# A change to a kernel

A Trainium2 kernel in raw Bass. Each change is traced through the code before it is run; then its result is given, and at the end why.

## The inputs

From the reference program:

~~~python
kernel_name = 'mk_sandwich_d1_jaxref_r8_7b3f67'
_drawn_inputs = setup_inputs
def setup_inputs(seed: int=0):
    np.random.seed(seed)
    _w = jnp.asarray
    def _L0_attn_setup():
        import jax, jax.numpy as jnp
        import numpy as np
        B, S, D, H, HD = (2, 256, 128, 16, 64)
        key = jax.random.key(seed)
        ks = jax.random.split(key, 5)
        sc = 1.0 / np.sqrt(D)
        return {'x': jax.random.normal(ks[0], (B, S, D), jnp.float32), 'Wq': jax.random.normal(ks[1], (D, H, HD), jnp.float32) * sc, 'bq': jnp.zeros((H, HD), jnp.float32), 'Wk': jax.random.normal(ks[2], (D, H, HD), jnp.float32) * sc, 'bk': jnp.zeros((H, HD), jnp.float32), 'Wv': jax.random.normal(ks[3], (D, H, HD), jnp.float32) * sc, 'bv': jnp.zeros((H, HD), jnp.float32), 'Wo': jax.random.normal(ks[4], (H, HD, D), jnp.float32) * (1.0 / np.sqrt(H * HD)), 'bo': jnp.zeros((D,), jnp.float32)}
    _L0_attn_in = _L0_attn_setup()
    def _L0_ffn_setup():
        import jax, jax.numpy as jnp
        import numpy as np
        D_MODEL, D_FF, RANK = (128, 512, 32)
        B, S = (4, 512)
        key = jax.random.key(seed)
        ks = jax.random.split(key, 7)
        return {'x': jax.random.normal(ks[0], (B, S, D_MODEL), dtype=jnp.float32), 'U1': jax.random.normal(ks[1], (D_MODEL, RANK), dtype=jnp.float32) * 0.02, 'V1': jax.random.normal(ks[2], (RANK, D_FF), dtype=jnp.float32) * 0.02, 'b1': jnp.zeros((D_FF,), dtype=jnp.float32), 'U2': jax.random.normal(ks[3], (D_FF, RANK), dtype=jnp.float32) * 0.02, 'V2': jax.random.normal(ks[4], (RANK, D_MODEL), dtype=jnp.float32) * 0.02, 'b2': jnp.zeros((D_MODEL,), dtype=jnp.float32)}
    _L0_ffn_in = _L0_ffn_setup()
    _d = {'L0_attn_x': _L0_attn_in['x'], 'L0_attn_Wq': _L0_attn_in['Wq'], 'L0_attn_bq': _L0_attn_in['bq'], 'L0_attn_Wk': _L0_attn_in['Wk'], 'L0_attn_bk': _L0_attn_in['bk'], 'L0_attn_Wv': _L0_attn_in['Wv'], 'L0_attn_bv': _L0_attn_in['bv'], 'L0_attn_Wo': _L0_attn_in['Wo'], 'L0_attn_bo': _L0_attn_in['bo'], 'L0_ffn_U1': _L0_ffn_in['U1'], 'L0_ffn_V1': _L0_ffn_in['V1'], 'L0_ffn_b1': _L0_ffn_in['b1'], 'L0_ffn_U2': _L0_ffn_in['U2'], 'L0_ffn_V2': _L0_ffn_in['V2'], 'L0_ffn_b2': _L0_ffn_in['b2']}
    _x0 = _d['L0_attn_x']
    _d['L0_attn_x'] = jax.random.normal(jax.random.fold_in(jax.random.key(seed), 1), (2, 2048, 128), dtype=_x0.dtype)
    del _x0
    return _d
def setup_inputs(seed=0):
    import zlib
    import numpy as np
    out = dict(_drawn_inputs(seed))
    spreads = {'L0_attn_bq': (0.0, 0.269),
     'L0_attn_bk': (0.0, 0.8),
     'L0_attn_bv': (0.0, 0.1),
     'L0_attn_bo': (0.0, 0.1),
     'L0_ffn_b1': (0.0, 0.408),
     'L0_ffn_b2': (0.0, 0.1)}
    factors = {'L0_ffn_U1': 8.0, 'L0_ffn_V1': 8.0, 'L0_ffn_U2': 3.36, 'L0_ffn_V2': 2.795}
    for name, (base, spread) in spreads.items():
        noise = np.random.default_rng([zlib.crc32(name.encode()), seed]).standard_normal(out[name].shape)
        drawn = base * np.exp(spread * noise) if base else spread * noise
        out[name] = jnp.asarray(drawn.astype(out[name].dtype))
    for name, factor in factors.items():
        out[name] = (out[name] * factor).astype(out[name].dtype)
    return out
~~~

## The kernel

This version passes the check below. Parts that the changes do not touch are left out, as marked.

~~~python
import concourse.bass as bass
from concourse import mybir
from contextlib import ExitStack
F32 = mybir.dt.float32
F32R = mybir.dt.float32r
ALU = mybir.AluOpType
ACT = mybir.ActivationFunctionType
AX = mybir.AxisListType
P = 128
B, S, D = 2, 2048, 128
H, HD = 16, 64
FF, RANK = 512, 32
EPS = 1e-5
PAIRS = H // 2
T = S // P
CH = 512
NC = S // CH
TC = CH // P
STEPS = NC * T
PRING = 4
SCALE = float(HD) ** -0.5
SCORE_N = 2 * STEPS
PV_N = STEPS
MAXN = 2 * TC * NC * NC
SUM_N = NC * (T // 2 - 1)
KQ_N = 2 * NC
KQ_DMA_N = 6 * 16 * NC // 2
M_DMA_N = 2 * 16 * NC // 2
W_DMA_N = 6 * 16 // B
WO_DMA_N = 16 // B
UNIT_COUNTS = sorted({SCORE_N, PV_N, MAXN, SUM_N, KQ_N, KQ_DMA_N, M_DMA_N, NC, W_DMA_N, WO_DMA_N})
K_AT = [0, 1, 2, 3]
V_AT = [8, 12, 18, 20]
Q_AT = [4, 16, 30, 44]
PAIRS_OF_MAX = TC * NC * NC
MAX_FIRST = 6
def max_step(r):
    return MAX_FIRST + r * (STEPS - MAX_FIRST) // PAIRS_OF_MAX
M_LAG = 3
M_AT = [max_step(TC * NC * (c + 1) - 1) + M_LAG for c in range(NC)]
M_LATE = M_AT[-1] - STEPS
def prep_order():
    ops = [(K_AT[c], "K", c) for c in range(NC)] + [(V_AT[c], "V", c) for c in range(NC)]
    ops += [(Q_AT[c], "Q", c) for c in range(NC)] + [(M_AT[c], "M", c) for c in range(NC - 1)]
    return sorted(ops)
PREP = prep_order()
def build(nc, x, Wq, bq, Wk, bk, Wv, bv, Wo, bo, U1, V1, b1, U2, V2, b2, out):
# ... lines 48 to 57 left out
    with ctx:
        def sb(name, shape, dt=F32):
            return ctx.enter_context(nc.sbuf_tensor(name, shape, dt))
        def sem(name):
            return ctx.enter_context(nc.semaphore(name))
# ... lines 63 to 75 left out
        kq_f32 = sb("kq_f32", [P, 2, CH])
        k_hi = sb("k_hi", [P, 2, CH], F32R)
        k_lo = sb("k_lo", [P, 2, CH], F32R)
        q_hi = sb("q_hi", [P, 2, CH], F32R)
        q_lo = sb("q_lo", [P, 2, CH], F32R)
        probs = sb("probs", [P, PRING, 2, CH])
        sum_even = sb("sum_even", [P, 2, CH])
        sum_odd = sb("sum_odd", [P, 2, CH])
        sum_all = sb("sum_all", [P, 2, CH])
        denom = sb("denom", [P, CH])
        o_norm = sb("o_norm", [P, CH])
        max_part = sb("max_part", [P, 2, 2 * TC, NC])
        neg_max = sb("neg_max", [P, 2, 2 * TC])
        max_rows = sb("max_rows", [2 * TC, 2, P], F32R)
        ln_stats = sb("ln_stats", [P, 2, TC, 6])
        ln_mv = sb("ln_mv", [P, 2, TC, 2])
        ln_rstd = sb("ln_rstd", [P, 2, TC])
        ln_var = sb("ln_var", [P, 2, TC])
        minus_half = sb("minus_half", [P, TC])
        def bank(name):
            return ctx.enter_context(nc.psum_tensor(name, [P, CH], F32))
        score_ps = [bank(f"score_ps{h}") for h in range(2)]
        max_ps = [bank(f"max_ps{h}") for h in range(2)]
        o_ps = [bank(f"o_ps{n}") for n in range(2)]
        proj_ps = bank("proj_ps")
        tail_ps = bank("tail_ps")
        names = """half_ready eps_added const_ready x_in0 x_in1 stats_done mv_done rstd_done xn_done xnT_ps_ready xnT_done y_init
            w_in wo_in k_ps q_ps v_ps m_ps kq_evac kq_hi_done kq_split v_done
            m_evac k_dma0 k_dma1 q_dma0 q_dma1 m_dma0 m_dma1 ones_row
            score_ready exp_done pv_done sum_even_done sum_odd_done sum_all_done
            denom_ps_ready denom_done o_norm_done wo_ps_ready y_done max_ready max_done neg_max_done""".split()
        s = {n: sem(n) for n in names}
        k_dma, q_dma, m_dma = ([s[f"{n}_dma{j}"] for j in range(2)] for n in "kqm")
        class Pair:
            def __init__(self, eng, number, base, spare, shift=0):
                self.eng, self.number, self.base, self.spare, self.shift = eng, number, base, spare, shift
            def __add__(self, n):
                return Pair(self.eng, self.number, self.base, self.spare, self.shift + n)
            def __sub__(self, n):
                return self + -n
        def at(unit, per_unit, n):
            i, b = unit
            n += b * per_unit
            if isinstance(i, int):
                return i * B * per_unit + n
            n += i.shift * B * per_unit
            if n == 0:
                return i.base[per_unit]
            spare = i.spare.pop(0)
            i.spare.append(spare)
            i.eng.reg_add(spare, i.base[per_unit], n)
            return spare
        def number(i):
            return i if isinstance(i, int) else i.number + i.shift
        def is_first(unit):
            return isinstance(unit[0], int) and unit == (0, 0)
        def following(unit):
            i, b = unit
            return (i, 1) if b == 0 else (i + 1, 0)
        def proj_free(pe, v, kind, c, prev):
            if prev is None:
                return
            k, pc, pv = prev
            if k in "KQ":
                pe.wait_ge(s["kq_evac"], at(pv, KQ_N, pc + 1 + (NC if k == "Q" else 0)))
            elif k == "V":
                pe.wait_ge(s["v_done"], at(pv, NC, pc + 1))
            else:
                pe.wait_ge(s["m_evac"], at(pv, NC, pc + 1))
        class Pe:
            def __init__(self, pe):
                self.pe = pe
            def project(self, v, kind, c, prev):
                pe, b = self.pe, v[1]
                proj_free(pe, v, kind, c, prev)
                cols = slice(b * S + c * CH, b * S + (c + 1) * CH)
                if kind == "K":
                    if c == 0:
                        pe.wait_ge(s["w_in"], at((v[0], 0), W_DMA_N, 6 * 16))
                    nc.tensor.matmul(proj_ps[:], w_qkv[:, 1, :], xnT[:, cols],
                                     start=True, stop=True).then_inc(s["k_ps"], 1)
                elif kind == "Q":
                    nc.tensor.matmul(proj_ps[:], w_qkv[:, 0, :], xnT[:, cols],
                                     start=True, stop=True).then_inc(s["q_ps"], 1)
                elif kind == "V":
                    for t in range(TC):
                        at0 = b * S + c * CH + t * P
                        last = nc.tensor.matmul(proj_ps[:, t * P:(t + 1) * P], xnT[:, at0:at0 + P],
                                                w_qkv[:, 2, :], start=True, stop=True)
                    last.then_inc(s["v_ps"], 1)
                else:
                    pe.wait_ge(s["neg_max_done"], at(v, NC, c + 1))
                    nc.tensor.matmul(proj_ps[0:2 * TC, 0:P], neg_max[:, c % 2, :], ident[:],
                                     start=True, stop=True).then_inc(s["m_ps"], 1)
# ... lines 170 to 216 left out
            def denominators(self, u, c):
                pe = self.pe
                pe.wait_ge(s["sum_all_done"], at(u, NC, c + 1))
                if not (is_first(u) and c == 0):
                    pe.wait_ge(s["y_done"], at(u, NC, c))
                for h in range(2):
                    last = nc.tensor.matmul(tail_ps[h * HD:(h + 1) * HD, :], ones[:], sum_all[:, h, :],
                                            start=True, stop=True)
                last.then_inc(s["denom_ps_ready"], 1)
            def out_projection(self, u, c):
                pe = self.pe
                pe.wait_ge(s["o_norm_done"], at(u, NC, c + 1))
                if c == 0 and u[1] == 0:
                    pe.wait_ge(s["wo_in"], at(u, WO_DMA_N, 16))
                for t in range(TC):
                    last = nc.tensor.matmul(tail_ps[:, t * D:(t + 1) * D], o_norm[:, t * P:(t + 1) * P],
                                            w_o[:], start=True, stop=True)
                last.then_inc(s["wo_ps_ready"], 1)
            def prepare_alone(self, v):
                prev = None
                for _, kind, c in PREP:
# ... lines 238 to 241 left out
                    if kind == "Q":
                        for r in range(TC * NC * c, TC * NC * (c + 1)):
                            self.max_pair(v, r)
                        if c < NC - 1:
                            self.project(v, "M", c, prev)
                            prev = ("M", c, v)
            def unit(self, u, before, last=False):
                v = following(u)
                prev = (PREP[-1][1], PREP[-1][2], u) if before is not None else ("Q", NC - 1, u)
# ... lines 251 to 268 left out
                        for r in range(PAIRS_OF_MAX):
                            if max_step(r) == st:
                                self.max_pair(v, r)
                    if st == M_LATE:
                        self.project(u, "M", NC - 1, prev)
                        prev = ("M", NC - 1, u)
        SUM_AT, DENOM_AT, NORM_AT, WO_AT, Y_AT = 2, 3, 4, 7, 8
        def act_evac(act, v, kind, c):
            if kind in "KQ":
                n = c + (NC if kind == "Q" else 0)
                act.wait_ge(s["k_ps" if kind == "K" else "q_ps"], at(v, NC, c + 1))
                if not (is_first(v) and n < 2):
                    act.wait_ge(s["kq_split"], at(v, KQ_N, n - 1))
                j = 1 if kind == "K" else 0
                hi = k_hi if kind == "K" else q_hi
                if not (is_first(v) and c < 2):
                    dma = k_dma if kind == "K" else q_dma
                    act.wait_ge(dma[c % 2], at(v, KQ_DMA_N, 6 * 16 * (c // 2)))
                    if kind == "Q":
                        act.wait_ge(s["max_ready"], at(v, MAXN, 2 * TC * NC * (c - 1)))
                nc.scalar.activation(hi[:, c % 2, :], proj_ps[:], ACT.Identity,
                                     bias=b_qk[:, j:j + 1]).then_inc(s["kq_hi_done"], 1)
                nc.scalar.activation(kq_f32[:, n % 2, :], proj_ps[:], ACT.Identity,
                                     bias=b_qk[:, j:j + 1]).then_inc(s["kq_evac"], 1)
            elif kind == "M":
                act.wait_ge(s["m_ps"], at(v, NC, c + 1))
                if not (is_first(v) and c < 2):
                    act.wait_ge(m_dma[c % 2], at(v, M_DMA_N, 2 * 16 * (c // 2)))
                nc.scalar.activation(max_rows[:, c % 2, :], proj_ps[0:2 * TC, 0:P],
                                     ACT.Copy).then_inc(s["m_evac"], 1)
        def act_unit(act, u, before, last=False):
            v = following(u)
            for st in range(STEPS):
                for h in range(2):
                    act.wait_ge(s["score_ready"], at(u, SCORE_N, 2 * st + h + 1))
                    if h == 0 and not (is_first(u) and st < PRING):
                        act.wait_ge(s["pv_done"], at(u, PV_N, st - PRING + 1))
                        if st >= PRING or before is not None:
                            w, ws = (u, st - PRING) if st >= PRING else (before, st - PRING + STEPS)
                            wc, wk = ws // T, ws % T
                            if wk % 2 == 0:
                                act.wait_ge(s["sum_even_done"], at(w, SUM_N, wc * (T // 2 - 1) + max(wk // 2, 1)))
                            else:
                                act.wait_ge(s["sum_odd_done"], at(w, SUM_N, wc * (T // 2 - 1) + max(wk // 2, 1)))
                    nc.scalar.activation(probs[:, st % PRING, h, :], score_ps[h][:], ACT.Exp,
                                         scale=SCALE).then_inc(s["exp_done"], 1)
                if not last:
                    for at_step, kind, pc in PREP:
                        if at_step == st:
                            act_evac(act, v, kind, pc)
                if st == M_LATE:
                    act_evac(act, u, "M", NC - 1)
        def dve_max(dve, v, r):
            for h in range(2):
                c, qt, kc = r // (TC * NC), r // NC % TC, r % NC
                dve.wait_ge(s["max_ready"], at(v, MAXN, 2 * r + h + 1))
                if qt == 0 and kc == 0 and h == 0 and not (is_first(v) and c < 2):
                    dve.wait_ge(s["neg_max_done"], at(v, NC, c - 1))
                nc.vector.reduce_max(max_part[:, c % 2, h * TC + qt, kc:kc + 1], max_ps[h][:],
                                     AX.X).then_inc(s["max_done"], 1)
        def dve_neg_max(dve, v, c):
            dve.wait_ge(s["max_done"], at(v, MAXN, 2 * TC * NC * (c + 1)))
            if not (is_first(v) and c < 2):
                dve.wait_ge(s["m_ps"], at(v, NC, c - 1))
            nc.vector.tensor_reduce(neg_max[:, c % 2, :], max_part[:, c % 2, :, :], AX.X, ALU.max,
                                    negate=True).then_inc(s["neg_max_done"], 1)
        def dve_v(dve, v, c, before_v):
            b = v[1]
            dve.wait_ge(s["v_ps"], at(v, NC, c + 1))
            if c == 0 and before_v is not None:
                dve.wait_ge(s["pv_done"], at(before_v, PV_N, PV_N))
            nc.vector.tensor_tensor(v_sb[b][:, c * TC:(c + 1) * TC, :],
                                    proj_ps[:].rearrange("p (t n) -> p t n", t=TC),
                                    b_v[:].unsqueeze(1).to_broadcast([P, TC, P]), ALU.add).then_inc(s["v_done"], 1)
        def dve_tail(dve, u, c, kt):
            if kt == SUM_AT:
                dve.wait_ge(s["sum_even_done"], at(u, SUM_N, (c + 1) * (T // 2 - 1)))
                dve.wait_ge(s["sum_odd_done"], at(u, SUM_N, (c + 1) * (T // 2 - 1)))
                if not (is_first(u) and c == 0):
                    dve.wait_ge(s["denom_ps_ready"], at(u, NC, c))
                nc.vector.tensor_tensor(sum_all[:], sum_even[:], sum_odd[:], ALU.add).then_inc(s["sum_all_done"], 1)
            if kt == NORM_AT:
                dve.wait_ge(s["denom_ps_ready"], at(u, NC, c + 1))
                nc.vector.reciprocal(denom[:], tail_ps[:]).then_inc(s["denom_done"], 1)
                dve.wait_ge(s["denom_done"], at(u, NC, c + 1))
                dve.wait_ge(s["pv_done"], at(u, PV_N, (c + 1) * T))
                if not (is_first(u) and c == 0):
                    dve.wait_ge(s["wo_ps_ready"], at(u, NC, c))
                nc.vector.tensor_tensor(o_norm[:], o_ps[c % 2][:], denom[:], ALU.mult).then_inc(s["o_norm_done"], 1)
            if kt == Y_AT:
                b = u[1]
                dve.wait_ge(s["wo_ps_ready"], at(u, NC, c + 1))
                part = y_acc[:, b * T + c * TC:b * T + (c + 1) * TC, :]
                nc.vector.tensor_tensor(part, tail_ps[:].rearrange("p (t n) -> p t n", t=TC), part,
                                        ALU.add).then_inc(s["y_done"], 1)
        def dve_even(dve, u, st):
            c, kt = st // T, st % T
            n = c * (T // 2 - 1) + kt // 2
            dve.wait_ge(s["exp_done"], at(u, SCORE_N, 2 * st + 2))
            if kt == 2:
                if not (is_first(u) and c == 0):
                    dve.wait_ge(s["sum_all_done"], at(u, NC, c))
                a = probs[:, (st - 2) % PRING, :, :]
            else:
                dve.wait_ge(s["sum_even_done"], at(u, SUM_N, n - 1))
                a = sum_even[:]
            nc.vector.tensor_tensor(sum_even[:], a, probs[:, st % PRING, :, :], ALU.add).then_inc(s["sum_even_done"], 1)
        def dve_unit(dve, u, before, last=False):
            v = following(u)
            for st in range(STEPS):
                c, kt = st // T, st % T
                if not last:
                    for r in range(PAIRS_OF_MAX):
                        if max_step(r) == st:
                            dve_max(dve, v, r)
                    for at_step, kind, pc in PREP:
                        if kind == "V" and at_step == st:
                            dve_v(dve, v, pc, before)
                        if kind == "M" and at_step - 1 == st:
                            dve_neg_max(dve, v, pc)
                if st == M_LATE - 1:
                    dve_neg_max(dve, u, NC - 1)
                if kt in (SUM_AT, NORM_AT, Y_AT):
                    done = (u, c - 1) if c else (before, NC - 1)
                    if done[0] is not None:
                        dve_tail(dve, *done, kt)
                if (kt - 1) % 2 == 0 and kt - 1 >= 2:
                    dve_even(dve, u, st - 1)
        def pool_split(pool, v, kind, c):
            n = c + (NC if kind == "Q" else 0)
            hi, lo = (k_hi, k_lo) if kind == "K" else (q_hi, q_lo)
            pool.wait_ge(s["kq_evac"], at(v, KQ_N, n + 1))
            nc.gpsimd.tensor_tensor(lo[:, c % 2, :], kq_f32[:, n % 2, :], hi[:, c % 2, :].bitcast(F32),
                                    ALU.subtract).then_inc(s["kq_split"], 1)
        def pool_odd(pool, u, st):
            c, kt = st // T, st % T
            n = c * (T // 2 - 1) + kt // 2
            pool.wait_ge(s["exp_done"], at(u, SCORE_N, 2 * st + 2))
            if kt == 3:
                if not (is_first(u) and c == 0):
                    pool.wait_ge(s["sum_all_done"], at(u, NC, c))
                a = probs[:, (st - 2) % PRING, :, :]
            else:
                pool.wait_ge(s["sum_odd_done"], at(u, SUM_N, n - 1))
                a = sum_odd[:]
            nc.gpsimd.tensor_tensor(sum_odd[:], a, probs[:, st % PRING, :, :], ALU.add).then_inc(s["sum_odd_done"], 1)
        def pool_unit(pool, u, before, last=False):
            v = following(u)
            for st in range(STEPS):
                kt = st % T
                if not last:
                    for at_step, kind, pc in PREP:
                        if kind in "KQ" and at_step == st:
                            pool_split(pool, v, kind, pc)
                if kt % 2 == 1 and kt >= 3:
                    pool_odd(pool, u, st)
        def sp_weights(sp, i):
            for dst, src in ((w_qkv[:, 0, :], wq_v[i]), (w_qkv[:, 1, :], wk_v[i]), (w_qkv[:, 2, :], wv_v[i]),
                             (b_qk[:, 0:1], bq_v[i].unsqueeze(1)), (b_qk[:, 1:2], bk_v[i].unsqueeze(1)),
                             (b_v[:], bv_v[i].partition_broadcast(P))):
                sp.dma_start(dst, src).then_inc(s["w_in"], 16)
        def sp_k(sp, v, c, free_after=None):
            b = v[1]
            split, read = at(v, KQ_N, c + 1), free_after and at(free_after, SCORE_N, 0)
            sp.wait_ge(s["kq_split"], split)
            if free_after is not None:
                sp.wait_ge(s["score_ready"], read)
            cols, j = slice(c * CH, (c + 1) * CH), c % 2
            for h in range(2):
                rows = slice(h * HD, (h + 1) * HD)
                sp.dma_start(k_dup[b][0:HD, h, cols].bitcast(F32), k_hi[rows, j, :].bitcast(F32)).then_inc(k_dma[j], 16)
                sp.dma_start(k_dup[b][HD:P, h, cols].bitcast(F32), k_hi[rows, j, :].bitcast(F32)).then_inc(k_dma[j], 16)
                sp.dma_start(k_low[b][0:HD, h, cols].bitcast(F32), k_lo[rows, j, :].bitcast(F32)).then_inc(k_dma[j], 16)
        def sp_q(sp, v, c, u):
            split, read = at(v, KQ_N, NC + c + 1), u and at(u, SCORE_N, 2 * T * (c + 1))
            sp.wait_ge(s["kq_split"], split)
            if u is not None:
                sp.wait_ge(s["score_ready"], read)
            cols, j = slice(c * CH, (c + 1) * CH), c % 2
            for h in range(2):
                rows = slice(h * HD, (h + 1) * HD)
                sp.dma_start(q_split[0:HD, h, cols].bitcast(F32), q_hi[rows, j, :].bitcast(F32)).then_inc(q_dma[j], 16)
                sp.dma_start(q_split[HD:P, h, cols].bitcast(F32), q_lo[rows, j, :].bitcast(F32)).then_inc(q_dma[j], 16)
                sp.dma_start(q_max[0:HD, h, cols].bitcast(F32), q_hi[rows, j, :].bitcast(F32)).then_inc(q_dma[j], 16)
        def sp_m(sp, v, c):
            sp.wait_ge(s["m_evac"], at(v, NC, c + 1))
            for h in range(2):
                dst = q_max[HD:HD + 1, h, c * CH:(c + 1) * CH].bitcast(F32).rearrange("o (t n) -> o t n", t=TC)
                sp.dma_start(dst, max_rows[h * TC:(h + 1) * TC, c % 2, :].bitcast(F32)).then_inc(m_dma[c % 2], 16)
        def sp_unit(sp, u, before, last=False):
            v = following(u)
            if last:
                sp_m(sp, u, NC - 1)
                return
            sp_k(sp, v, 0, free_after=None if before is None else u)
            sp_k(sp, v, 1)
            sp_m(sp, u, NC - 1)
            sp_k(sp, v, 2)
            sp_k(sp, v, 3)
            if u[1] == 0 and before is not None:
                sp.wait_ge(s["wo_ps_ready"], at(u, NC, 0))
                sp.dma_start(w_o[:], wo_v[number(u[0])]).then_inc(s["wo_in"], 16)
            for c in range(NC):
                if c == NC - 1 and u[1] == 0:
                    projected, evacuated, v_done = at(v, NC, NC), at(v, KQ_N, KQ_N), at(v, NC, NC)
                    sp.wait_ge(s["q_ps"], projected)
                    sp.wait_ge(s["kq_evac"], evacuated)
                    sp.wait_ge(s["v_done"], v_done)
                    if not isinstance(u[0], int) or u[0] < PAIRS - 1:
                        sp_weights(sp, number(u[0]) + 1)
                sp_q(sp, v, c, u)
                if c < NC - 1:
                    sp_m(sp, v, c)
        def units(name, eng, unit_fn):
            unit_fn(eng, (0, 0), None)
            unit_fn(eng, (0, 1), (0, 0))
            base = {n: eng.alloc_register(f"{name}_after_{n}") for n in UNIT_COUNTS}
            spare = [eng.alloc_register(f"{name}_wait_value{k}") for k in range(4)]
            for n, r in base.items():
                eng.reg_mov(r, B * n)
            with eng.Fori(1, PAIRS - 1) as number:
                i = Pair(eng, number, base, spare)
                unit_fn(eng, (i, 0), (i - 1, 1))
                unit_fn(eng, (i, 1), (i, 0))
                for n, r in base.items():
                    eng.reg_add(r, r, B * n)
            n = PAIRS - 1
            unit_fn(eng, (n, 0), (n - 1, 1))
            unit_fn(eng, (n, 1), (n, 0), last=True)
        NG = B * NC
# ... lines 499 to 508 left out
        b1c = probs[:, 2, 1, RANK:RANK + FF // P]
        u2 = probs[:, 2, 1, P:2 * P].rearrange("p (f r) -> p f r", f=FF // P)
        v2 = probs[0:RANK, 3, 0, 0:D]
        b2r = probs[:, 3, 1, 0:D]
        hT = v_sb[0][:].rearrange("p t n -> p (t n)").rearrange("p (f n) -> p f n", f=FF // P)
        x1 = v_sb[1][:].rearrange("p t n -> p (t n)").rearrange("p (r t d) -> p r t d", r=4, t=TC)
        xnT2 = [sum_even[:, j, :] for j in range(2)]
        pT = [sum_odd[0:RANK, j, :] for j in range(2)]
        qT = [sum_all[0:RANK, j, :] for j in range(2)]
        z = [kq_f32[:, j, :].rearrange("p (t d) -> p t d", t=TC) for j in range(2)]
        block = ctx.enter_context(nc.Block())
        @block.sync
        def _(sp):
            for g in range(NG):
# ... lines 523 to 525 left out
                if g == 1:
                    sp_weights(sp, 0)
                    sp.dma_start(w_o[:], wo_v[0]).then_inc(s["wo_in"], 16)
                    sp.dma_start(y_acc[:, 0, :], bo.partition_broadcast(P)).then_inc(s["y_init"], 16)
            first = (0, 0)
            for c in range(NC):
# ... lines 532 to 537 left out
            u = (PAIRS - 1, B - 1)
            sp.wait_ge(s["pv_done"], at(u, PV_N, PV_N))
            sp.wait_ge(s["sum_all_done"], at(u, NC, NC))
            for dst, src in ((u1, U1), (v1, V1), (b1c, b1.rearrange("(f p) -> p f", p=P)),
                             (u2, U2.rearrange("(f p) r -> p f r", p=P)), (v2, V2),
                             (b2r, b2.partition_broadcast(P))):
                sp.dma_start(dst, src, allow_slow_non_contiguous=dst is b1c).then_inc(f["ffn_w_in"], 16)
            for g in range(NG + 1):
                if g < NG:
# ... lines 547 to 554 left out
        @block.gpsimd
        def _(pool):
            def inverse_deviation(slot, mv_ready, added, rstd_ready, n):
                pool.wait_ge(mv_ready, n + 1)
                nc.gpsimd.tensor_scalar(ln_var[:, slot, :], ln_mv[:, slot, :, 1], EPS, None, ALU.add).then_inc(added, 1)
                pool.wait_ge(added, n + 1)
                nc.gpsimd.tensor_tensor(ln_rstd[:, slot, :], ln_var[:, slot, :], minus_half[:],
                                        ALU.pow).then_inc(rstd_ready, 1)
            nc.gpsimd.memset(minus_half[:], -0.5).then_inc(s["half_ready"], 1)
            pool.wait_ge(s["half_ready"], 1)
            nc.gpsimd.memset(ident[:], 0.0).then_inc(s["const_ready"], 1)
            pool.wait_ge(s["const_ready"], 1)
            nc.gpsimd.affine_select(out=ident[:], in_=ident[:], compare_op=ALU.not_equal, fill=1.0, base=0,
                                    pattern=[[-1, P]], channel_multiplier=1).then_inc(s["const_ready"], 1)
            nc.gpsimd.memset(ones[:], 1.0).then_inc(s["const_ready"], 1)
            pool.wait_ge(s["const_ready"], 3)
            for b in range(B):
                if b:
                    pool.wait_ge(s["ones_row"], b)
                nc.gpsimd.memset(k_low[b][HD:HD + 1, :, :].bitcast(F32), 1.0).then_inc(s["ones_row"], 1)
            pool.wait_ge(s["ones_row"], B)
            for g in range(NG):
                inverse_deviation(g % 2, s["mv_done"], s["eps_added"], s["rstd_done"], g)
# ... lines 578 to 589 left out
        def _(act):
            for g in range(NG):
                act.wait_ge(s["xnT_ps_ready"], g + 1)
                nc.scalar.activation(xnT[:, g * CH:(g + 1) * CH], o_ps[g % 2][:], ACT.Copy).then_inc(s["xnT_done"], 1)
            first = (0, 0)
            for _, kind, c in PREP:
                if kind in "KQ":
                    act_evac(act, first, kind, c)
                if kind == "Q" and c < NC - 1:
                    act_evac(act, first, "M", c)
            units("act", act, act_unit)
            for g in range(NG):
                j = g % 2
                act.wait_ge(f["f_xT_ps"], g + 1)
                if g >= 2:
                    act.wait_ge(f["f_p_ps"], g - 1)
                nc.scalar.activation(xnT2[j], score_ps[0][:], ACT.Copy).then_inc(f["f_xT"], 1)
                act.wait_ge(f["f_p_ps"], g + 1)
                if g >= 2:
                    act.wait_ge(f["f_h_ps"], (g - 1) * (FF // P))
                nc.scalar.activation(pT[j], score_ps[1][0:RANK, :], ACT.Copy).then_inc(f["f_p"], 1)
                if g == 0:
                    act.wait_ge(f["ffn_w_in"], 6 * 16)
                for k in range(FF // P):
                    act.wait_ge(f["f_h_ps"], g * (FF // P) + k + 1)
                    if g >= 1 and k == 0:
                        act.wait_ge(f["f_q_ps"], g)
                    nc.scalar.activation(hT[:, k, :], (max_ps + o_ps)[k][:], ACT.Gelu_apprx_tanh,
                                         bias=b1c[:, k:k + 1]).then_inc(f["f_h"], 1)
                act.wait_ge(f["f_q_ps"], g + 1)
                if g >= 2:
                    act.wait_ge(f["f_z_ps"], g - 1)
                nc.scalar.activation(qT[j], proj_ps[0:RANK, :], ACT.Copy).then_inc(f["f_q"], 1)
        @block.vector
        def _(dve):
            ln_count = {}
            def layer_norm(tiles, outs, slot, S1, S2, S3, SO, n):
                for t in range(TC):
                    ins = nc.vector.bn_stats(ln_stats[:, slot, t, :], tiles[t])
# ... lines 629 to 646 left out
            dve.wait_ge(s["y_init"], 16)
            nc.vector.tensor_copy(y_acc[:, 1:B * T, :], y_acc[:, 0:1, :].to_broadcast([P, B * T - 1, D])).then_inc(s["y_init"], 16)
            first = (0, 0)
            for _, kind, c in PREP:
# ... lines 651 to 653 left out
                    for r in range(TC * NC * c, TC * NC * (c + 1)):
                        dve_max(dve, first, r)
                    if c < NC - 1:
                        dve_neg_max(dve, first, c)
            units("dve", dve, dve_unit)
            u = (PAIRS - 1, B - 1)
            dve_tail(dve, u, NC - 1, SUM_AT)
            dve_tail(dve, u, NC - 1, NORM_AT)
            dve_tail(dve, u, NC - 1, Y_AT)
            dve.wait_ge(s["y_done"], end)
            for g in range(NG + 1):
                if g < NG:
                    j = g % 2
                    yt = y_acc[:, g * TC:(g + 1) * TC, :]
# ... lines 668 to 670 left out
                    dve.wait_ge(g_in[j], 16 * (g // 2 + 1))
                    nc.vector.tensor_tensor(x1[:, g % 4], yt, xg[:, j], ALU.add).then_inc(f["f_x1"], 1)
                    dve.wait_ge(f["f_x1"], g + 1)
                    if g >= 2:
# ... lines 675 to 677 left out
                if g >= 1:
# ... lines 679 to 685 left out
                    nc.vector.tensor_tensor(z[j], tail_ps[:].rearrange("p (t d) -> p t d", t=TC),
                                            b2r.unsqueeze(1).to_broadcast([P, TC, D]), ALU.add).then_inc(f["f_z"], 1)
                    dve.wait_ge(f["f_z"], e + 1)
                    layer_norm([z[j][:, t, :] for t in range(TC)], [z[j][:, t, :] for t in range(TC)], 1,
                               f["f_st3"], f["f_mv3"], f["f_rs3"], f["f_zn"], e)
                    dve.wait_ge(f["f_zn"], TC * (e + 1))
                    nc.vector.tensor_tensor(z[j], z[j], x1[:, e % 4], ALU.add).then_inc(f["f_out"], 1)
        @block.tensor
        def _(pe):
# ... lines 695 to 745 left out
_INS = ['L0_attn_x', 'L0_attn_Wq', 'L0_attn_bq', 'L0_attn_Wk', 'L0_attn_bk', 'L0_attn_Wv', 'L0_attn_bv',
        'L0_attn_Wo', 'L0_attn_bo', 'L0_ffn_U1', 'L0_ffn_V1', 'L0_ffn_b1', 'L0_ffn_U2', 'L0_ffn_V2', 'L0_ffn_b2']
def kernel(**inputs):
# ... lines 749 to 754 left out
    for name in _INS:
        a = _np.ascontiguousarray(inputs[name])
        arrays[f"in_{name}"] = a
        args.append(nc.dram_tensor(f"in_{name}", a.shape, _mybir.dt.from_np(a.dtype), kind="ExternalInput").ap())
    x = arrays["in_L0_attn_x"]
    args.append(nc.dram_tensor("block_out", x.shape, _mybir.dt.from_np(x.dtype), kind="ExternalOutput").ap())
# ... lines 761 to 763 left out
~~~

## The check

Each version is built for the chip and then run in the instruction-level simulator with its race detector on. The run must end, and the outputs must be finite and agree with the reference within bounds. A version can fail by a data race, a semaphore race, a deadlock, NaN or inf, wrong values, a read of memory that it has not written, or a refusal by the build. The simulator fills memory that was never written with NaN and refuses most reads of bytes that still belong to an earlier tile.

## Change 1, to the kernel above

~~~diff
--- before.py
+++ after.py
@@ -22,13 +22,17 @@
 SCORE_N = 2 * STEPS
 PV_N = STEPS
 MAXN = 2 * TC * NC * NC
-SUM_N = NC * (T // 2 - 1)
+DVE_TILES = [0, 2, 5, 8, 11, 15]
+POOL_TILES = [t for t in range(T) if t not in DVE_TILES]
+DVE_ADDS, POOL_ADDS = len(DVE_TILES) - 1, len(POOL_TILES) - 1
+DVE_SUM_N, POOL_SUM_N = NC * DVE_ADDS, NC * POOL_ADDS
+TAIL_DMA_N = NC * 2 * 16
 KQ_N = 2 * NC
 KQ_DMA_N = 6 * 16 * NC // 2
 M_DMA_N = 2 * 16 * NC // 2
 W_DMA_N = 6 * 16 // B
 WO_DMA_N = 16 // B
-UNIT_COUNTS = sorted({SCORE_N, PV_N, MAXN, SUM_N, KQ_N, KQ_DMA_N, M_DMA_N, NC, W_DMA_N, WO_DMA_N})
+UNIT_COUNTS = sorted({SCORE_N, PV_N, MAXN, DVE_SUM_N, POOL_SUM_N, TAIL_DMA_N, NC * 16, KQ_N, KQ_DMA_N, M_DMA_N, NC, W_DMA_N, WO_DMA_N})
 K_AT = [0, 1, 2, 3]
 V_AT = [8, 12, 18, 20]
 Q_AT = [4, 16, 30, 44]
@@ -36,7 +40,7 @@
 MAX_FIRST = 6
 def max_step(r):
     return MAX_FIRST + r * (STEPS - MAX_FIRST) // PAIRS_OF_MAX
-M_LAG = 3
+M_LAG = 4
 M_AT = [max_step(TC * NC * (c + 1) - 1) + M_LAG for c in range(NC)]
 M_LATE = M_AT[-1] - STEPS
 def prep_order():
@@ -79,10 +83,11 @@
         q_hi = sb("q_hi", [P, 2, CH], F32R)
         q_lo = sb("q_lo", [P, 2, CH], F32R)
         probs = sb("probs", [P, PRING, 2, CH])
-        sum_even = sb("sum_even", [P, 2, CH])
-        sum_odd = sb("sum_odd", [P, 2, CH])
+        dve_sum = sb("dve_sum", [P, 2, CH])
+        pool_sum = sb("pool_sum", [P, 2, CH])
         sum_all = sb("sum_all", [P, 2, CH])
         denom = sb("denom", [P, CH])
+        denom_col = sb("denom_col", [P, CH // HD])
         o_norm = sb("o_norm", [P, CH])
         max_part = sb("max_part", [P, 2, 2 * TC, NC])
         neg_max = sb("neg_max", [P, 2, 2 * TC])
@@ -92,6 +97,7 @@
         ln_rstd = sb("ln_rstd", [P, 2, TC])
         ln_var = sb("ln_var", [P, 2, TC])
         minus_half = sb("minus_half", [P, TC])
+        denom_dram = nc.dram_tensor("denom_scratch", (2, CH), F32, kind="Internal").ap()
         def bank(name):
             return ctx.enter_context(nc.psum_tensor(name, [P, CH], F32))
         score_ps = [bank(f"score_ps{h}") for h in range(2)]
@@ -102,7 +108,7 @@
         names = """half_ready eps_added const_ready x_in0 x_in1 stats_done mv_done rstd_done xn_done xnT_ps_ready xnT_done y_init
             w_in wo_in k_ps q_ps v_ps m_ps kq_evac kq_hi_done kq_split v_done
             m_evac k_dma0 k_dma1 q_dma0 q_dma1 m_dma0 m_dma1 ones_row
-            score_ready exp_done pv_done sum_even_done sum_odd_done sum_all_done
+            score_ready exp_done pv_done dve_sum_done pool_sum_done recip_done denom_copied col_dma scratch_dma denom_dma sum_all_done
             denom_ps_ready denom_done o_norm_done wo_ps_ready y_done max_ready max_done neg_max_done""".split()
         s = {n: sem(n) for n in names}
         k_dma, q_dma, m_dma = ([s[f"{n}_dma{j}"] for j in range(2)] for n in "kqm")
@@ -272,7 +278,7 @@
                     if st == M_LATE:
                         self.project(u, "M", NC - 1, prev)
                         prev = ("M", NC - 1, u)
-        SUM_AT, DENOM_AT, NORM_AT, WO_AT, Y_AT = 2, 3, 4, 7, 8
+        SUM_AT, DENOM_AT, RECIP_AT, NORM_AT, WO_AT, Y_AT = 2, 3, 6, 10, 11, 12
         def act_evac(act, v, kind, c):
             if kind in "KQ":
                 n = c + (NC if kind == "Q" else 0)
@@ -296,6 +302,11 @@
                     act.wait_ge(m_dma[c % 2], at(v, M_DMA_N, 2 * 16 * (c // 2)))
                 nc.scalar.activation(max_rows[:, c % 2, :], proj_ps[0:2 * TC, 0:P],
                                      ACT.Copy).then_inc(s["m_evac"], 1)
+        def act_denom(act, u, c):
+            act.wait_ge(s["denom_ps_ready"], at(u, NC, c + 1))
+            if not (is_first(u) and c == 0):
+                act.wait_ge(s["o_norm_done"], at(u, NC, c))
+            nc.scalar.activation(denom[:], tail_ps[:], ACT.Copy).then_inc(s["denom_copied"], 1)
         def act_unit(act, u, before, last=False):
             v = following(u)
             for st in range(STEPS):
@@ -306,12 +317,15 @@
                         if st >= PRING or before is not None:
                             w, ws = (u, st - PRING) if st >= PRING else (before, st - PRING + STEPS)
                             wc, wk = ws // T, ws % T
-                            if wk % 2 == 0:
-                                act.wait_ge(s["sum_even_done"], at(w, SUM_N, wc * (T // 2 - 1) + max(wk // 2, 1)))
+                            if wk in DVE_TILES:
+                                act.wait_ge(s["dve_sum_done"], at(w, DVE_SUM_N, wc * DVE_ADDS + max(DVE_TILES.index(wk), 1)))
                             else:
-                                act.wait_ge(s["sum_odd_done"], at(w, SUM_N, wc * (T // 2 - 1) + max(wk // 2, 1)))
+                                act.wait_ge(s["pool_sum_done"], at(w, POOL_SUM_N, wc * POOL_ADDS + max(POOL_TILES.index(wk), 1)))
                     nc.scalar.activation(probs[:, st % PRING, h, :], score_ps[h][:], ACT.Exp,
                                          scale=SCALE).then_inc(s["exp_done"], 1)
+                done = (u, st // T - 1) if st >= T else (before, NC - 1)
+                if done[0] is not None and st % T == DENOM_AT:
+                    act_denom(act, *done)
                 if not last:
                     for at_step, kind, pc in PREP:
                         if at_step == st:
@@ -342,15 +356,16 @@
                                     b_v[:].unsqueeze(1).to_broadcast([P, TC, P]), ALU.add).then_inc(s["v_done"], 1)
         def dve_tail(dve, u, c, kt):
             if kt == SUM_AT:
-                dve.wait_ge(s["sum_even_done"], at(u, SUM_N, (c + 1) * (T // 2 - 1)))
-                dve.wait_ge(s["sum_odd_done"], at(u, SUM_N, (c + 1) * (T // 2 - 1)))
+                dve.wait_ge(s["dve_sum_done"], at(u, DVE_SUM_N, (c + 1) * DVE_ADDS))
+                dve.wait_ge(s["pool_sum_done"], at(u, POOL_SUM_N, (c + 1) * POOL_ADDS))
                 if not (is_first(u) and c == 0):
                     dve.wait_ge(s["denom_ps_ready"], at(u, NC, c))
-                nc.vector.tensor_tensor(sum_all[:], sum_even[:], sum_odd[:], ALU.add).then_inc(s["sum_all_done"], 1)
+                nc.vector.tensor_tensor(sum_all[:], dve_sum[:], pool_sum[:], ALU.add).then_inc(s["sum_all_done"], 1)
+            if kt == RECIP_AT:
+                dve.wait_ge(s["col_dma"], at(u, TAIL_DMA_N, 2 * 16 * (c + 1)))
+                nc.vector.reciprocal(denom_col[:], denom_col[:]).then_inc(s["recip_done"], 1)
             if kt == NORM_AT:
-                dve.wait_ge(s["denom_ps_ready"], at(u, NC, c + 1))
-                nc.vector.reciprocal(denom[:], tail_ps[:]).then_inc(s["denom_done"], 1)
-                dve.wait_ge(s["denom_done"], at(u, NC, c + 1))
+                dve.wait_ge(s["denom_dma"], at(u, TAIL_DMA_N, 2 * 16 * (c + 1)))
                 dve.wait_ge(s["pv_done"], at(u, PV_N, (c + 1) * T))
                 if not (is_first(u) and c == 0):
                     dve.wait_ge(s["wo_ps_ready"], at(u, NC, c))
@@ -361,18 +376,20 @@
                 part = y_acc[:, b * T + c * TC:b * T + (c + 1) * TC, :]
                 nc.vector.tensor_tensor(part, tail_ps[:].rearrange("p (t n) -> p t n", t=TC), part,
                                         ALU.add).then_inc(s["y_done"], 1)
-        def dve_even(dve, u, st):
+        def add_tile(eng, u, st, tiles, done, total):
             c, kt = st // T, st % T
-            n = c * (T // 2 - 1) + kt // 2
-            dve.wait_ge(s["exp_done"], at(u, SCORE_N, 2 * st + 2))
-            if kt == 2:
+            k, adds = tiles.index(kt), len(tiles) - 1
+            if k == 0:
+                return
+            eng.wait_ge(s["exp_done"], at(u, SCORE_N, 2 * st + 2))
+            if k == 1:
                 if not (is_first(u) and c == 0):
-                    dve.wait_ge(s["sum_all_done"], at(u, NC, c))
-                a = probs[:, (st - 2) % PRING, :, :]
+                    eng.wait_ge(s["sum_all_done"], at(u, NC, c))
+                so_far = probs[:, (st - kt + tiles[0]) % PRING, :, :]
             else:
-                dve.wait_ge(s["sum_even_done"], at(u, SUM_N, n - 1))
-                a = sum_even[:]
-            nc.vector.tensor_tensor(sum_even[:], a, probs[:, st % PRING, :, :], ALU.add).then_inc(s["sum_even_done"], 1)
+                eng.wait_ge(done, at(u, NC * adds, c * adds + k - 1))
+                so_far = total[:]
+            eng.tensor_tensor(total[:], so_far, probs[:, st % PRING, :, :], ALU.add).then_inc(done, 1)
         def dve_unit(dve, u, before, last=False):
             v = following(u)
             for st in range(STEPS):
@@ -388,30 +405,20 @@
                             dve_neg_max(dve, v, pc)
                 if st == M_LATE - 1:
                     dve_neg_max(dve, u, NC - 1)
-                if kt in (SUM_AT, NORM_AT, Y_AT):
+                if kt in (SUM_AT, RECIP_AT, NORM_AT, Y_AT):
                     done = (u, c - 1) if c else (before, NC - 1)
                     if done[0] is not None:
                         dve_tail(dve, *done, kt)
-                if (kt - 1) % 2 == 0 and kt - 1 >= 2:
-                    dve_even(dve, u, st - 1)
+                if st and (st - 1) % T in DVE_TILES:
+                    add_tile(dve, u, st - 1, DVE_TILES, s["dve_sum_done"], dve_sum)
+                elif st == 0 and before is not None and T - 1 in DVE_TILES:
+                    add_tile(dve, before, STEPS - 1, DVE_TILES, s["dve_sum_done"], dve_sum)
         def pool_split(pool, v, kind, c):
             n = c + (NC if kind == "Q" else 0)
             hi, lo = (k_hi, k_lo) if kind == "K" else (q_hi, q_lo)
             pool.wait_ge(s["kq_evac"], at(v, KQ_N, n + 1))
             nc.gpsimd.tensor_tensor(lo[:, c % 2, :], kq_f32[:, n % 2, :], hi[:, c % 2, :].bitcast(F32),
                                     ALU.subtract).then_inc(s["kq_split"], 1)
-        def pool_odd(pool, u, st):
-            c, kt = st // T, st % T
-            n = c * (T // 2 - 1) + kt // 2
-            pool.wait_ge(s["exp_done"], at(u, SCORE_N, 2 * st + 2))
-            if kt == 3:
-                if not (is_first(u) and c == 0):
-                    pool.wait_ge(s["sum_all_done"], at(u, NC, c))
-                a = probs[:, (st - 2) % PRING, :, :]
-            else:
-                pool.wait_ge(s["sum_odd_done"], at(u, SUM_N, n - 1))
-                a = sum_odd[:]
-            nc.gpsimd.tensor_tensor(sum_odd[:], a, probs[:, st % PRING, :, :], ALU.add).then_inc(s["sum_odd_done"], 1)
         def pool_unit(pool, u, before, last=False):
             v = following(u)
             for st in range(STEPS):
@@ -420,8 +427,8 @@
                     for at_step, kind, pc in PREP:
                         if kind in "KQ" and at_step == st:
                             pool_split(pool, v, kind, pc)
-                if kt % 2 == 1 and kt >= 3:
-                    pool_odd(pool, u, st)
+                if kt in POOL_TILES:
+                    add_tile(pool, u, st, POOL_TILES, s["pool_sum_done"], pool_sum)
         def sp_weights(sp, i):
             for dst, src in ((w_qkv[:, 0, :], wq_v[i]), (w_qkv[:, 1, :], wk_v[i]), (w_qkv[:, 2, :], wv_v[i]),
                              (b_qk[:, 0:1], bq_v[i].unsqueeze(1)), (b_qk[:, 1:2], bk_v[i].unsqueeze(1)),
@@ -450,6 +457,17 @@
                 sp.dma_start(q_split[0:HD, h, cols].bitcast(F32), q_hi[rows, j, :].bitcast(F32)).then_inc(q_dma[j], 16)
                 sp.dma_start(q_split[HD:P, h, cols].bitcast(F32), q_lo[rows, j, :].bitcast(F32)).then_inc(q_dma[j], 16)
                 sp.dma_start(q_max[0:HD, h, cols].bitcast(F32), q_hi[rows, j, :].bitcast(F32)).then_inc(q_dma[j], 16)
+        def sp_denom(sp, u, c):
+            sp.wait_ge(s["denom_copied"], at(u, NC, c + 1))
+            for h in range(2):
+                rows = slice(h * HD, (h + 1) * HD)
+                sp.dma_start(denom_col[rows, :], denom[h * HD:h * HD + 1, :]).then_inc(s["col_dma"], 16)
+            sp.wait_ge(s["recip_done"], at(u, NC, c + 1))
+            sp.dma_start(denom_dram.rearrange("h (p n) -> (h p) n", p=HD), denom_col[:]).then_inc(s["scratch_dma"], 16)
+            sp.wait_ge(s["scratch_dma"], at(u, NC * 16, 16 * (c + 1)))
+            for h in range(2):
+                sp.dma_start(denom[h * HD:(h + 1) * HD, :],
+                             denom_dram[h].partition_broadcast(HD)).then_inc(s["denom_dma"], 16)
         def sp_m(sp, v, c):
             sp.wait_ge(s["m_evac"], at(v, NC, c + 1))
             for h in range(2):
@@ -459,12 +477,17 @@
             v = following(u)
             if last:
                 sp_m(sp, u, NC - 1)
+                sp_denom(sp, before, NC - 1)
+                for c in range(NC):
+                    sp_denom(sp, u, c)
                 return
             sp_k(sp, v, 0, free_after=None if before is None else u)
             sp_k(sp, v, 1)
             sp_m(sp, u, NC - 1)
             sp_k(sp, v, 2)
             sp_k(sp, v, 3)
+            if before is not None:
+                sp_denom(sp, before, NC - 1)
             if u[1] == 0 and before is not None:
                 sp.wait_ge(s["wo_ps_ready"], at(u, NC, 0))
                 sp.dma_start(w_o[:], wo_v[number(u[0])]).then_inc(s["wo_in"], 16)
@@ -478,6 +501,7 @@
                         sp_weights(sp, number(u[0]) + 1)
                 sp_q(sp, v, c, u)
                 if c < NC - 1:
+                    sp_denom(sp, u, c)
                     sp_m(sp, v, c)
         def units(name, eng, unit_fn):
             unit_fn(eng, (0, 0), None)
@@ -512,8 +536,8 @@
         b2r = probs[:, 3, 1, 0:D]
         hT = v_sb[0][:].rearrange("p t n -> p (t n)").rearrange("p (f n) -> p f n", f=FF // P)
         x1 = v_sb[1][:].rearrange("p t n -> p (t n)").rearrange("p (r t d) -> p r t d", r=4, t=TC)
-        xnT2 = [sum_even[:, j, :] for j in range(2)]
-        pT = [sum_odd[0:RANK, j, :] for j in range(2)]
+        xnT2 = [dve_sum[:, j, :] for j in range(2)]
+        pT = [pool_sum[0:RANK, j, :] for j in range(2)]
         qT = [sum_all[0:RANK, j, :] for j in range(2)]
         z = [kq_f32[:, j, :].rearrange("p (t d) -> p t d", t=TC) for j in range(2)]
         block = ctx.enter_context(nc.Block())
@@ -598,6 +622,7 @@
                 if kind == "Q" and c < NC - 1:
                     act_evac(act, first, "M", c)
             units("act", act, act_unit)
+            act_denom(act, (PAIRS - 1, B - 1), NC - 1)
             for g in range(NG):
                 j = g % 2
                 act.wait_ge(f["f_xT_ps"], g + 1)
@@ -657,7 +682,9 @@
                         dve_neg_max(dve, first, c)
             units("dve", dve, dve_unit)
             u = (PAIRS - 1, B - 1)
+            add_tile(dve, u, STEPS - 1, DVE_TILES, s["dve_sum_done"], dve_sum)
             dve_tail(dve, u, NC - 1, SUM_AT)
+            dve_tail(dve, u, NC - 1, RECIP_AT)
             dve_tail(dve, u, NC - 1, NORM_AT)
             dve_tail(dve, u, NC - 1, Y_AT)
             dve.wait_ge(s["y_done"], end)
~~~

### Trace

1. The hunks, in order.
- Constants: `SUM_N` becomes `DVE_SUM_N`, `POOL_SUM_N`, with `TAIL_DMA_N` added. Tiles: DVE [0,2,5,8,11,15], Pool [1,3,4,6,7,9,10,12,13,14]. `UNIT_COUNTS` follows.
- `M_LAG` 3 to 4.
- Buffers: sums renamed; `denom_col` [128,8] and DRAM `denom_dram` (2,512) added.
- Semaphores: `dve_sum_done`, `pool_sum_done`, `recip_done`, `denom_copied`, `col_dma`, `scratch_dma`, `denom_dma`.
- Tail steps: 2, 3, 6, 10, 11, 12.
- `act_denom` copies `tail_ps` to `denom`; the ring waits in `act_unit` use the new lists.
- `dve_tail`: new RECIP on `denom_col`; NORM loses its reciprocal and two waits.
- `add_tile` replaces `dve_even` and `pool_odd`; both units call it.
- `sp_denom` is new and is called in `sp_unit`.
- FFN aliases are renamed; final calls are added on Activation and Vector.

2. Counts. DVE_ADDS=5 and POOL_ADDS=9, so unit totals are 20 and 36. TAIL_DMA_N=128 and NC*16=64. Every per-unit number that the changed code passes to `at` (20, 36, 128, 64, 4) is in `UNIT_COUNTS`. In the loop, `at(before, 128, 128)` with `before=(i-1,1)` gives 128+128-256=0 and returns `i.base[128]`, as intended. `at(before, 20, 19)` gives -1 on top of the base, also right. The base set grows by one register.

3. Does every tile enter one sum exactly once? At `k == 1` the Vector sum reads slot `(st - kt + 0) % 4` and tile 2; Pool reads tile 1's slot and tile 3. Later adds take one tile each. Vector runs tile 15 one step late, at st=16, 32, 48, at st=0 of the next unit through `before`, and after `units` for the last. All 16 tiles are covered.

4. Can Exp overwrite a tile before its add? At st=4, wk=0, the wait is `dve_sum_done` >= max(0,1)=1, the add that reads tiles 0 and 2. At st=5 it is `pool_sum_done` >= 1, which reads tiles 1 and 3. Tile 15 of chunk c is guarded by c*5+5, and tile 14 by c*9+9. At st=3 of a later unit the wait is for the Vector add made at its st=0, which needs only an earlier Exp and Vector's add before it, so there is no cycle. The unchanged `pv_done` wait protects the TensorE reader.

5. Sum reuse. `sum_all` waits for 5(c+1) and 9(c+1). The next first add on each engine waits `sum_all_done` >= c in unit terms. Vector issues SUM at kt=2 and its own tile 2 add at kt=3; Pool's first add is at kt=3. The WAR on `sum_all` keeps the `denom_ps_ready` wait.

6. `M_LAG`: max_step(15)=19, max_step(31)=34, max_step(47)=48, max_step(63)=63. `M_AT` becomes 23, 38, 52, 67 and `M_LATE` 3. PREP order stays K0-3, Q0, V0, V1, Q1, V2, V3, M0, Q2, M1, Q3, M2. `neg_max` runs at 22, 37, 51 and, for the late one, 2. `dve_max` at r=32 (step 35) wants the chunk 0 result from step 22, and r=48 (step 49) wants the one from 37. Both precede.

7. Does step 3 form a cycle? Activation there does Exp, then `act_denom`, then the K3 evacuation, then M. `act_denom` waits `denom_ps_ready`. TensorE's late M waits through `proj_free` for K3's `kq_evac`. If TensorE put M before the denominators, both would hang. The printed end of `unit` has `if st == M_LATE:` as the last statement of the step, while the call of `denominators` is in lines left out. A call at `DENOM_AT` in that body comes before M. K3 itself waits only for K2's evacuation at step 2. The denominators need `sum_all_done` from Vector step 2, whose late `neg_max` needs only maxima through step 63 of the previous unit. On the printed order the step advances.

8. Sync queue, middle unit. It does K0, K1, M3 of u (Activation step 3), K2, K3, then the previous chunk 3's denominator. RECIP is at Vector step 6 and NORM at 10. Nothing ahead of this in the queue needs a step beyond 3. TensorE's projection at 11 releases the `w_o` load. For c=0, `sp_q` needs score count 32 (step 15), then `sp_denom(u,0)` needs Activation 19 and Vector 22, and NORM is at 26. For c=1, M0 is at 23, score 64 comes at step 31, and RECIP is at 38. For c=2, M1 is at 38, score 96 comes at step 47, and RECIP is at 54. Activation's Q3 at 44 needs `sp_q(v,1,u)`, issued after step 31 and M0. M2 at 52 needs chunk 0's M DMAs. No wait points forward.

9. First and last units. `before is None` skips the old-chunk work for (0,0). The last unit issues `sp_m`, the old chunk 3, then four `sp_denom` calls. Chunk 3's are answered by the final `act_denom` and the Vector tail. Each chunk gets exactly one call, so 32(c+1) on `col_dma` and `denom_dma` are full counts.

10. `denom` accesses. Activation writes it after the previous `o_norm_done`. Sync reads rows 0 and 64 after `denom_copied`. Vector waits for both column DMAs, then reciprocates `denom_col` in place and increments `recip_done`. Sync writes DRAM after that and waits `scratch_dma` before the broadcast reads. The Trainium skill's DMA page says that queue order does not order dependent DMAs and only the full completion count does; `sp.wait_ge(s["scratch_dma"], at(u, NC * 16, 16 * (c + 1)))` is that wait. The broadcast overwrites `denom` only after `recip_done`, which followed the full `col_dma` count, so the row reads are over.

11. Reuse of the scratch. The next `denom_col` write follows the completed scratch read. The next DRAM write waits the next `recip_done`, issued after Vector waited `denom_dma` at NORM. Two DMAs share a semaphore, but the waits take the sum of both, and the next pair starts only after `o_norm_done` releases Activation. No partial count can satisfy a wait.

12. `tail_ps`. Removing the Vector read leaves Activation as the denominator's reader. TensorE overwrites after `o_norm_done`, which transitively follows `denom_copied`. The next denominators wait `y_done`. This satisfies the PSUM page's rule of keeping engines apart by bank and quadrant.

13. Values. All 64 rows of a head hold the same sum, so row h*64 suffices. `denom_col[h*64+p, n]` holds query 8p+n; `"h (p n) -> (h p) n"` stores it at 8p+n, and the broadcast returns it to all 64 rows. The reciprocal is applied once.

14. Is the column DMA legal? Its destination is [64,8] and its source [1,512]: 512 elements each, last dimension contiguous, partitions in dim 0 on both sides. The Trainium skill states no rule against differing shapes. The unchanged `sp_m` pairs [1,4,128] with [4,128], so exact rank equality is not demanded, though [1,512] against [64,8] is a wider mismatch. This stays a residual build risk. `denom_col` costs 32 bytes per partition. Pool still touches only SBUF.

15. FFN reuse. Weights enter `probs` after all `pv_done` and `sum_all_done`, which include the late tile 15 add. The renamed aliases keep the old shapes.

16. Forecast: a pass. No fault was found. The riskiest new access is the chain that rewrites `denom` by DMA, closed by the `scratch_dma` wait and by Vector's `denom_dma` wait for 2*16*(c+1). Doubt remains over the differing DMA shapes and the hidden place of the denominators in step 3.

Verdict before the run: it passes the check (chance of passing: 80 in 100).

### Result

The version passed the check.

## Why change 1 passed

A near version deadlocked:

~~~text
DeadlockException: Deadlock detected!
simulate(): machine quiescent with 36 timeline(s) still parked — deadlock:
  core 0 I-15672: parked on SemWait { wait: SyncWait { sync_type: semaphore, id: 143, ant_name: Some("o_norm_done"), wait_mode: sem_ge_imm, wait_value: Some(64), wait_reg: None }, receive_overhead_ns: 29 }
  core 0 I-1826: parked on SemWait { wait: SyncWait { sync_type: semaphore, id: 156, ant_name: Some("f_mv1"), wait_mode: sem_ge_imm, wait_value: Some(1), wait_reg: None }, receive_overhead_ns: 35 }
[cut]
~~~

From that version to this one:

~~~diff
--- before.py
+++ after.py
@@ -623,4 +623,5 @@
                     act_evac(act, first, "M", c)
             units("act", act, act_unit)
+            act_denom(act, (PAIRS - 1, B - 1), NC - 1)
             for g in range(NG):
                 j = g % 2
~~~

The new tail needs an Activation copy for every chunk. In `act_unit`, `done = (u, st // T - 1) if st >= T else (before, NC - 1)` runs each copy one chunk late, so chunk 3 of a unit is copied by the following unit. The last unit has none. The line `act_denom(act, (PAIRS - 1, B - 1), NC - 1)` after `units` supplies that copy.

There are 8 pairs, 2 batches and 4 chunks, so 64 copies. Without the line `denom_copied` stops at 63, and the last `sp_denom` waits for 64. No column DMA then reaches Vector's RECIP, no DRAM write and broadcast reach NORM, and `o_norm_done` stays at 63. The near run shows this: I-15672 is parked on `o_norm_done` with value 64, likely TensorE's last `out_projection`. I-1826, parked on `f_mv1` >= 1, is likely Pool in the feed-forward phase, which Vector never starts because its tail comes first. The message does not name the engines.

The deciding rule comes from the code: the increments must reach the value waited for. In the passing version the full `scratch_dma` count also orders the DRAM write before the broadcast. The DMA page of the Trainium skill requires that wait, because a queue does not order dependent DMAs.

On a chip. No chip run of this version is shown, and a pass in the simulator leaves that open.

The trace in hindsight. The forecast was right. Step 9 decided it: each chunk gets one `sp_denom` call, and chunk 3 of the last unit is "answered by the final `act_denom` and the Vector tail". The near run confirms that this call is needed.

Step 7's "K3 itself waits only for K2's evacuation" holds only for TensorE's projection. Activation's K3 evacuation also waits for `k_ps`, for `kq_split` (2 within the unit) and for `k_dma[1]` (96 within the unit). All are supplied without step 3's M, so no cycle follows. Step 7 is false in saying that the late `neg_max` "needs only maxima through step 63 of the previous unit": `dve_neg_max` for chunk 3 also waits for `m_ps` (2 within the unit), which TensorE's M1 projection for that unit supplied during the previous unit, so again no cycle follows.

Step 7 also rested on left-out lines for where `denominators` is called. The pass settles for the simulator both that order and the build doubt of step 14 over [64,8] against [1,512].

To carry over. When per-chunk work moves to an engine that runs it one chunk late, check that the last chunk of the last unit has its call on every engine in the chain, and count increments against the final wait.
